# A change to a kernel

A Trainium2 kernel in Tile for eight cores. Each change is traced through the code before it is run; then its result is given, and at the end why.

## The inputs

From the reference program:

~~~python
kernel_name = 'mk_sandwich_d1_jaxref_r8_b0f2b5'
~~~

The reference program's inputs, by name, type and shape, before any split over the cores:

~~~text
L0_attn_x: bfloat16 [8, 256, 256]
L0_attn_Wq: bfloat16 [256, 256]
L0_attn_Wk: bfloat16 [256, 64]
L0_attn_Wv: bfloat16 [256, 64]
L0_attn_Wo: bfloat16 [256, 256]
L0_attn_b_out: bfloat16 [256]
L0_ffn_w_router: bfloat16 [8, 256]
L0_ffn_wg: bfloat16 [8, 640, 256]
L0_ffn_wu: bfloat16 [8, 640, 256]
L0_ffn_wd: bfloat16 [8, 256, 640]
L0_ffn_sg: bfloat16 [2, 640, 256]
L0_ffn_su: bfloat16 [2, 640, 256]
L0_ffn_sd: bfloat16 [2, 256, 640]
~~~

## The kernel

This version passes the check below.

~~~python
import numpy as np
import concourse.bass as bass
from concourse import mybir
F32 = mybir.dt.float32
BF = mybir.dt.bfloat16
H16 = mybir.dt.float16
ACT = mybir.ActivationFunctionType
ALU = mybir.AluOpType
AX = mybir.AxisListType
T, D, NH, NG, HD = 256, 256, 32, 8, 8
E, I = 8, 640
PMAX = 60000.0
FALLBACK = True
SCALE = 1.0 / np.sqrt(8.0)
NEG = -1.0e30
def input_shard_spec():
    return {"L0_attn_x": (("core_a", "core_b", "hbm"), None, None)}
def _consts():
    h = np.zeros((128, 1664), np.float32)
    h[:, 0:128] = np.eye(128)
    inv = 1.0 / 10000.0 ** (np.arange(0, HD, 2, dtype=np.float32) / HD)
    fr = np.outer(np.arange(T, dtype=np.float32), inv)
    p = np.arange(128)
    h[:, 128:128 + T] = np.cos(fr).T[p % 4]
    h[:, 128 + T:128 + 2 * T] = np.sin(fr).T[p % 4] * np.where(p % 8 < 4, -1.0, 1.0)[:, None]
    for k in range(4):
        h[:, 640 + 128 * k:768 + 128 * k] = ((p % 32) // 8 == k)[:, None]
        h[:, 1152 + 128 * k:1280 + 128 * k] = (p // 32 == k)[:, None]
    sel = np.zeros((128, 4, 128), np.float32)
    for j in range(4):
        for g in range(4):
            for d in range(8):
                sel[32 * g + 8 * j + d, j, 32 * g + d] = 1.0
    f = np.zeros((128, 142), np.float32)
    f[:, 0:128] = np.eye(128)
    for k in range(4):
        f[:, 128 + k] = (p % 32) // 8 == k
    f[:, 132] = p % 32 != 8
    f[:, 133] = -1.0 * (p % 32 == 8)
    for k in range(4):
        f[:, 134 + k] = p // 32 == k
    for tb in range(2):
        f[:, 138 + tb] = (p + 128 * tb) * 2.0 ** -7 + 2.0 ** -14
    b = np.zeros((128, 256), np.float32)
    b[:, 0:128] = np.where(p[None, :] > p[:, None], NEG, 0.0)
    b[:, 128:] = np.eye(128)
    return h, sel.reshape(128, 512), f, b
def kernel(tc, ins, outs):
    nc = tc.nc
    x_d = ins["L0_attn_x"]
    h_np, sel_np, f_np, b_np = _consts()
    import ml_dtypes
    ch_d = nc.inline_tensor(h_np.astype(np.float16), name="ch16")
    cs_d = nc.inline_tensor(sel_np.astype(np.float16), name="csel")
    cf_d = nc.inline_tensor(f_np, name="cf32")
    cb_d = nc.inline_tensor(b_np.astype(ml_dtypes.bfloat16), name="cbf")
    SYNC = mybir.DependencyInfo(mybir.DependencyClass.Sync, mybir.DependencyReason.DATA)
    with tc.sbuf_pool(name="w", bufs=1) as wp, tc.sbuf_pool(name="wk", bufs=3) as wk, \
            tc.psum_pool(name="ps", bufs=3) as ps:
        BUFS = {"s2": 3, "ms": 1, "pv": 1}
        def P(shape, dt, tag):
            return ps.tile(shape, dt, tag=tag, name=tag, bufs=BUFS[tag])
        def S2():
            return P([128, 2, 512], F32, "s2")
        MANUAL = {mybir.EngineType.PE, mybir.EngineType.Activation, mybir.EngineType.DVE, mybir.EngineType.Pool}
        msched = tc.manual_schedule(engines=MANUAL)
        msched.__enter__()
        res = wp.tile([128, 2, D + 2], BF, name="res")
        wz = wp.tile([128, 512], H16, name="wz")
        nc.vector.memset(wz[:], 0.0)
        wbank = P([128, 512], F32, "pv")
        def warm(n):
            for _ in range(n):
                nc.tensor.matmul(wbank[:], lhsT=wz[:, 0:128], rhs=wz[:], start=True, stop=True, skip_group_check=True)
        x_sb = wp.tile([128, 2, D], BF, name="x_sb")
        wq = wp.tile([128, 2, 256], BF, name="wq")
        wkk = wp.tile([128, 2, 64], BF, name="wkk")
        wv = wp.tile([128, 2, 64], BF, name="wv")
        ch = wp.tile([128, 640], H16, name="ch")
        cm = wp.tile([128, 2, 4, 128], H16, name="cm")
        cf = wp.tile([128, f_np.shape[1]], F32, name="cf")
        cb = wp.tile([128, 256], BF, name="cb")
        cs = wp.tile([128, 4, 128], H16, name="cs")
        wo = wp.tile([128, 2, 256], BF, name="wo")
        bo = wp.tile([1, 256], BF, name="bo")
        wr = wp.tile([8, 256], BF, name="wr")
        nc.sync.dma_start(out=x_sb[:, 0, :], in_=x_d[0, 0:128])
        nc.scalar.dma_start(out=wkk[:], in_=ins["L0_attn_Wk"].rearrange("(k p) c -> p k c", p=128))
        nc.sync.dma_start(out=wq[:], in_=ins["L0_attn_Wq"].rearrange("(k p) c -> p k c", p=128))
        nc.scalar.dma_start(out=ch[:], in_=ch_d[:, 0:640])
        nc.sync.dma_start(out=x_sb[:, 1, :], in_=x_d[0, 128:256])
        nc.scalar.dma_start(out=cm[:].rearrange("p a j t -> p (a j t)"), in_=ch_d[:, 640:1664])
        nc.sync.dma_start(out=wv[:], in_=ins["L0_attn_Wv"].rearrange("(k p) c -> p k c", p=128))
        def late_loads():
            nc.gpsimd.dma_start(out=wo[:], in_=ins["L0_attn_Wo"].rearrange("(k p) c -> p k c", p=128))
            nc.gpsimd.dma_start(out=bo[:], in_=ins["L0_attn_b_out"].rearrange("(o c) -> o c", o=1))
            nc.gpsimd.dma_start(out=cf[:], in_=cf_d[:, :])
            nc.gpsimd.dma_start(out=cb[:], in_=cb_d[:, :])
            nc.gpsimd.dma_start(out=wr[:], in_=ins["L0_ffn_w_router"][:, :])
            nc.gpsimd.dma_start(out=cs[:].rearrange("p j m -> p (j m)"), in_=cs_d[:, :])
        identh = ch[:, 0:128]
        cosT = ch[:, 128:128 + T]
        sinT = ch[:, 128 + T:128 + 2 * T]
        ident32 = cf[:, 0:128]
        lo = cf[:, 138:140]
        maskb = cb[:, 0:128]
        identb = cb[:, 128:256]
        nc.scalar.preload_act_table(ACT.Exp)
        nhalf = wp.tile([128, 2], F32, name="nhalf")
        nc.gpsimd.memset(nhalf[:], -0.5)
        econ = wp.tile([128, 8], F32, name="econ")
        nc.gpsimd.memset(econ[:], float(np.exp(1.0)))
        va = wp.tile([128, 2, NG, 9], H16, name="va")
        nc.gpsimd.memset(va[:, :, :, 8:9], 1.0)
        ones = wp.tile([1, 128], BF, name="ones")
        nc.gpsimd.memset(ones[:], 1.0)
        onec = wp.tile([128, 1], BF, name="onec")
        nc.gpsimd.memset(res[:, 0, D:D + 2], 0.0)
        nc.gpsimd.memset(onec[:], 1.0)
        rank = wp.tile([128, 8], F32, name="rank")
        for e in range(8):
            nc.gpsimd.memset(rank[:, e:e + 1], float(8 - e))
        warm(9)
        def ln_stats(src, name):
            mv = wk.tile([128, 2], F32, name=name + "mv")
            ve = wk.tile([128, 1], F32, name=name + "ve")
            rs = wk.tile([128, 1], F32, name=name + "rs")
            st = wk.tile([128, 6], F32, name=name + "st")
            first = nc.vector.bn_stats(out=st[:], in_=src)
            nc.vector.bn_aggr(out=mv[:], in_=st[:])
            nc.vector.tensor_scalar_add(out=ve[:], in0=mv[:, 1:2], scalar1=1e-5)
            nc.gpsimd.tensor_tensor(out=rs[:], in0=ve[:], in1=nhalf[:, 0:1], op=ALU.pow)
            return mv, rs, first
        wqk = wp.tile([128, 2, 2, 2, 256], BF, name="wqk")
        xnT = wp.tile([128, 2, T], H16, name="xnT")
        v1 = wq[:].rearrange("p k (h d) -> p k h d", d=8)
        kv = wkk[:].rearrange("p k (g d) -> p k g d", d=8)
        v2 = wqk[:, :, 1, 0, :].rearrange("p k (h d) -> p k h d", d=8)
        def ln1_apply(b, mv, rs):
            xn = wk.tile([128, D], H16, name="xn")
            nc.vector.tensor_scalar(out=xn[:], in0=x_sb[:, b, :], scalar1=mv[:, 0:1], scalar2=rs[:],
                                    op0=ALU.subtract, op1=ALU.mult)
            return xn
        def ln1_transpose(b, xn):
            tp = P([128, 2, 128], H16, "ms")
            for k in range(2):
                nc.tensor.transpose(tp[:, k, :], xn[:, 128 * k:128 * k + 128], identh)
            nc.scalar.copy(out=xnT[:, :, 128 * b:128 * b + 128], in_=tp[:])
        mv0, rs0, gate = ln_stats(x_sb[:, 0, :], "l1")
        for k in range(2):
            wka = wqk[:, k, 0, 1, :].rearrange("p (g j d) -> p g j d", g=8, j=4)
            wkr = wqk[:, k, 1, 1, :].rearrange("p (g j d) -> p g j d", g=8, j=4)
            nc.vector.tensor_copy(out=wka, in_=kv[:, k].unsqueeze(2).broadcast_to([128, 8, 4, 8]))
            nc.gpsimd.tensor_copy(out=wkr[:, :, :, 0:4], in_=kv[:, k, :, 4:8].unsqueeze(2).broadcast_to([128, 8, 4, 4]))
            nc.gpsimd.tensor_copy(out=wkr[:, :, :, 4:8], in_=kv[:, k, :, 0:4].unsqueeze(2).broadcast_to([128, 8, 4, 4]))
        nc.scalar.copy(out=v2[:, :, :, 0:4], in_=v1[:, :, :, 4:8])
        nc.scalar.copy(out=v2[:, :, :, 4:8], in_=v1[:, :, :, 0:4])
        xn0 = ln1_apply(0, mv0, rs0)
        ln1_transpose(0, xn0)
        warm(2)
        mv1, rs1, _ = ln_stats(x_sb[:, 1, :], "l1")
        xn1 = ln1_apply(1, mv1, rs1)
        late_loads()
        def tload(shape, name, src):
            t_ = wp.tile(shape, BF, name=name)
            i_ = nc.sync.dma_start_transpose(out=t_[:], in_=src)
            tc.add_manual_dep(i_.ins, gate.ins.name, SYNC, reason="weights after the first loads")
            return t_
        ffw = []
        for nm, e2 in [("s", 0)] + [("w", e) for e in range(4)]:
            g = tload([128, 2, 2 * I], f"{nm}g{e2}", ins[f"L0_ffn_{nm}g"][2 * e2:2 * e2 + 2].rearrange("e i h -> (e i) h"))
            u = tload([128, 2, 2 * I], f"{nm}u{e2}", ins[f"L0_ffn_{nm}u"][2 * e2:2 * e2 + 2].rearrange("e i h -> (e i) h"))
            d = tload([128, 5, 2 * D], f"{nm}d{e2}", ins[f"L0_ffn_{nm}d"][2 * e2:2 * e2 + 2].rearrange("e h i -> (e h) i"))
            ffw += [(g, u, d, 0), (g, u, d, 1)]
        qk = wp.tile([128, 2, 2, T], H16, name="qk")
        qbd = wp.tile([128, 2, 4, T], H16, name="qbd")
        kg = wp.tile([128, 2, 4, T], H16, name="kg")
        def project_pe(b):
            tsl = slice(128 * b, 128 * b + 128)
            pr = S2()
            prv = pr[:].rearrange("p a (q c t) -> p a q c t", q=2, c=2)
            for ar in (1, 0):
                for q in range(2):
                    for c in range(2):
                        for k in range(2):
                            w_ = wq[:, k, 128 * c:128 * c + 128] if (ar, q) == (0, 0) else wqk[:, k, ar, q, 128 * c:128 * c + 128]
                            nc.tensor.matmul(prv[:, ar, q, c, :], lhsT=w_, rhs=xnT[:, k, tsl], start=(k == 0), stop=(k == 1))
            return pr
        def rotary(b, pr):
            tsl = slice(128 * b, 128 * b + 128)
            r16 = wk.tile([128, 4, 128], H16, name="r16")
            nc.scalar.copy(out=r16[:], in_=pr[:, 1, :].rearrange("p (a t) -> p a t", a=4))
            t1 = wk.tile([128, 4, 128], H16, name="t1")
            nc.vector.tensor_tensor(out=t1[:], in0=pr[:, 0, :].rearrange("p (a t) -> p a t", a=4),
                                    in1=cosT[:, tsl].unsqueeze(1).broadcast_to([128, 4, 128]), op=ALU.mult)
            t2 = wk.tile([128, 4, 128], H16, name="t2")
            nc.vector.tensor_tensor(out=t2[:], in0=r16[:], in1=sinT[:, tsl].unsqueeze(1).broadcast_to([128, 4, 128]), op=ALU.mult)
            nc.vector.tensor_tensor(out=qk[:, :, :, tsl].rearrange("p q c t -> p (q c) t"), in0=t1[:], in1=t2[:], op=ALU.add)
            for hf in range(2):
                nc.vector.tensor_tensor(out=kg[:, hf, :, tsl], in0=qk[:, 1, hf, tsl].unsqueeze(1).broadcast_to([128, 4, 128]),
                                        in1=cm[:, 1], op=ALU.mult)
                nc.vector.tensor_tensor(out=qbd[:, hf, :, tsl], in0=qk[:, 0, hf, tsl].unsqueeze(1).broadcast_to([128, 4, 128]),
                                        in1=cm[:, 0], op=ALU.mult)
        def project_v(b):
            tsl = slice(128 * b, 128 * b + 128)
            v = P([128, 64], F32, "ms")
            for k in range(2):
                nc.tensor.matmul(v[:], lhsT=xnT[:, k, tsl], rhs=wv[:, k, :], start=(k == 0), stop=(k == 1))
            nc.scalar.copy(out=va[:, b, :, 0:8], in_=v[:].rearrange("p (g d) -> p g d", d=8))
        pr0 = project_pe(0)
        rotary(0, pr0)
        ln1_transpose(1, xn1)
        pr1 = project_pe(1)
        rotary(1, pr1)
        project_v(0)
        project_v(1)
        ctxT = wp.tile([128, 2, T], H16, name="ctxT")
        x1 = wp.tile([128, 2, D], F32, name="x1")
        xfT = wp.tile([128, 2, T], F32, name="xfT")
        xbT = wp.tile([128, 2, T], BF, name="xbT")
        every = wp.tile([128, 2, 8, D + 2], BF, name="every")
        okt = wp.tile([128, 2, NH], BF, name="okt")
        comb = wp.tile([128, 2, 8], F32, name="comb")
        wrT = wp.tile([128, 2, 8], F32, name="wrT")
        acc = wp.tile([128, 2, D], F32, name="acc")
        jobs = [[(0, u // 4, u % 4, 0), (0, (u + 1) // 4, (u + 1) % 4, 0)] for u in range(0, 8, 2)]
        jobs += [[(1, u // 4, u % 4, 0), (1, u // 4, u % 4, 1)] for u in range(8)]
        pts, pvt = {}, {}
        def S(i):
            st = S2()
            for z, (tb, hf, gg, sb) in enumerate(jobs[i]):
                nc.tensor.matmul(st[:, z, :], lhsT=kg[:, hf, gg, 128 * sb:128 * sb + 128],
                                 rhs=qbd[:, hf, :, 128 * tb:128 * tb + 128], start=True, stop=True, skip_group_check=True)
            pt = wk.tile([128, 2, 512], H16, name="pt", bufs=6)
            nc.scalar.activation(out=pt[:], in_=st[:], func=ACT.Exp, scale=float(SCALE))
            z0 = 0 if tb == 0 else 1
            sel = pt[:, z0:2, :].rearrange("p z (j t) -> p (z j) t", j=4)
            nc.gpsimd.affine_select(out=sel, in_=sel, pattern=[[0, 4 * (2 - z0)], [1, 128]], compare_op=ALU.is_ge,
                                    fill=0.0, base=0, channel_multiplier=-1)
            pts[i] = pt
        def V(i):
            pt = pts[i]
            for z, (tb, hf, gg, sb) in enumerate(jobs[i]):
                if sb != tb:
                    continue
                if tb not in pvt:
                    pvt[tb] = P([128, NH, 9], F32, "pv")
                for j in range(4):
                    for s2 in range(tb + 1):
                        nc.tensor.matmul(pvt[tb][:, 16 * hf + 4 * gg + j, :], lhsT=pt[:, s2 if tb else z, 128 * j:128 * j + 128],
                                         rhs=va[:, s2, 4 * hf + gg, :], start=(s2 == 0), stop=(s2 == tb))
        def check(tb, pv):
            hi = wk.tile([128, NH], F32, name="hi")
            nc.vector.tensor_scalar(out=hi[:], in0=pv[:, :, 8], scalar1=PMAX, scalar2=None, op0=ALU.is_le)
            nc.vector.scalar_tensor_tensor(out=okt[:, tb, :], in0=pv[:, :, 8], scalar=lo[:, tb:tb + 1], in1=hi[:],
                                           op0=ALU.is_ge, op1=ALU.mult)
        def post(tb, pv):
            tsl = slice(128 * tb, 128 * tb + 128)
            rc = wk.tile([128, NH], F32, name="rc")
            nc.vector.reciprocal(out=rc[:], in_=pv[:, :, 8])
            ctx = wk.tile([128, NH, 8], H16, name="ctx")
            nc.vector.tensor_tensor(out=ctx[:], in0=pv[:, :, 0:8], in1=rc[:].unsqueeze(2).broadcast_to([128, NH, 8]), op=ALU.mult)
            check(tb, pv)
            yield
            cp = P([128, 2, 128], H16, "ms")
            for k in range(2):
                nc.tensor.transpose(cp[:, k, :], ctx[:].rearrange("p h d -> p (h d)")[:, 128 * k:128 * k + 128], identh)
            nc.vector.tensor_copy(out=ctxT[:, :, tsl], in_=cp[:])
            yield
            ao = P([128, D], F32, "ms")
            nc.tensor.matmul(ao[:], lhsT=ones[:], rhs=bo[:], start=True, stop=False)
            for k in range(2):
                nc.tensor.matmul(ao[:], lhsT=ctxT[:, k, tsl], rhs=wo[:, k, :], start=False, stop=(k == 1))
            mv, rs, _ = ln_stats(ao[:], "l2")
            yield
            an = wk.tile([128, D], F32, name="an")
            nc.vector.tensor_scalar(out=an[:], in0=ao[:], scalar1=mv[:, 0:1], scalar2=rs[:], op0=ALU.subtract, op1=ALU.mult)
            nc.vector.tensor_tensor(out=x1[:, tb, :], in0=an[:], in1=x_sb[:, tb, :], op=ALU.add)
            mv, rs, _ = ln_stats(x1[:, tb, :], "l3")
            yield
            xnf = wk.tile([128, D], F32, name="xnf")
            nc.vector.tensor_scalar(out=xnf[:], in0=x1[:, tb, :], scalar1=mv[:, 0:1], scalar2=rs[:],
                                    op0=ALU.subtract, op1=ALU.mult)
            yield
            xp = P([128, 2, 128], F32, "ms")
            for k in range(2):
                nc.tensor.transpose(xp[:, k, :], xnf[:, 128 * k:128 * k + 128], ident32)
            nc.vector.tensor_copy(out=xbT[:, :, tsl], in_=xp[:])
            nc.vector.tensor_copy(out=xfT[:, :, tsl], in_=xp[:])
            yield
            lg = P([128, 8], F32, "ms")
            for k in range(2):
                nc.tensor.matmul(lg[:], lhsT=xfT[:, k, tsl], rhs=wrT[:, k, :], start=(k == 0), stop=(k == 1))
            nl = wk.tile([128, 8], F32, name="nl")
            nc.vector.tensor_scalar_mul(out=nl[:], in0=lg[:], scalar1=-1.0)
            sc = wk.tile([128, 8], F32, name="sc")
            nc.gpsimd.tensor_tensor(out=sc[:], in0=econ[:], in1=nl[:], op=ALU.pow)
            yield
            nc.vector.tensor_scalar_add(out=sc[:], in0=sc[:], scalar1=1.0)
            nc.vector.reciprocal(out=sc[:], in_=sc[:])
            cur = sc
            sels = []
            for r in range(2):
                mx = wk.tile([128, 1], F32, name="mx")
                nc.vector.reduce_max(out=mx[:], in_=cur[:], axis=AX.X)
                eq = wk.tile([128, 8], F32, name="eq")
                nc.vector.scalar_tensor_tensor(out=eq[:], in0=cur[:], scalar=mx[:], in1=rank[:], op0=ALU.is_equal, op1=ALU.mult)
                k1 = wk.tile([128, 1], F32, name="k1")
                nc.vector.reduce_max(out=k1[:], in_=eq[:], axis=AX.X)
                oh = wk.tile([128, 8], F32, name="oh")
                nc.vector.tensor_scalar(out=oh[:], in0=eq[:], scalar1=k1[:], scalar2=None, op0=ALU.is_equal)
                sels.append((mx, oh))
                if r == 0:
                    cur = wk.tile([128, 8], F32, name="cur2")
                    nc.vector.scalar_tensor_tensor(out=cur[:], in0=oh[:], scalar=-4.0, in1=sc[:], op0=ALU.mult, op1=ALU.add)
                yield
            tot = wk.tile([128, 1], F32, name="tot")
            nc.vector.tensor_tensor(out=tot[:], in0=sels[0][0][:], in1=sels[1][0][:], op=ALU.add)
            nc.vector.reciprocal(out=tot[:], in_=tot[:])
            sel = wk.tile([128, 8], F32, name="sel")
            nc.vector.tensor_tensor(out=sel[:], in0=sels[0][1][:], in1=sels[1][1][:], op=ALU.add)
            nc.vector.scalar_tensor_tensor(out=comb[:, tb, :], in0=sel[:], scalar=tot[:], in1=sc[:], op0=ALU.mult, op1=ALU.mult)
            yield
        def step(g, n=1):
            for _ in range(n):
                next(g, None)
        ORDER = [(0, 0), (1, 0), (2, 0), (0, 1), (1, 1), (2, 1), (3, 0), (4, 0), (3, 1), (4, 1)]
        def ffn(order):
            act = {}
            chunks = [(tb, 2 * p + q, c) for p, tb in order for q in range(2) for c in range(5)]
            pend = []
            seen = []
            def down(tb, n):
                if n == 0:
                    return
                ns = (0, 1) if n == 1 else (n,)
                y = P([128, D], F32, "ms" if len(seen) > 11 and len(seen) % 2 else "pv")
                seen.append(n)
                for m in ns:
                    _, _, dT, q = ffw[m]
                    for c in range(5):
                        nc.tensor.matmul(y[:], lhsT=act[tb, m, c], rhs=dT[:, c, D * q:D * q + D],
                                         start=(m == ns[0] and c == 0), stop=(m == n and c == 4))
                if n == 1:
                    nc.vector.tensor_copy(out=acc[:, tb, :], in_=y[:])
                else:
                    nc.vector.scalar_tensor_tensor(out=acc[:, tb, :], in0=y[:], scalar=comb[:, tb, n - 2:n - 1],
                                                   in1=acc[:, tb, :], op0=ALU.mult, op1=ALU.add)
                if n == 9:
                    final[0](tb)
            for i in range(0, len(chunks), 4):
                gu = S2()
                grp = chunks[i:i + 4]
                for z, (tb, n, c) in enumerate(grp):
                    gT, uT, _, q = ffw[n]
                    for a, w in ((0, gT), (1, uT)):
                        for k in range(2):
                            nc.tensor.matmul(gu[:, a, 128 * z:128 * z + 128], lhsT=w[:, k, I * q + 128 * c:I * q + 128 * c + 128],
                                             rhs=xbT[:, k, 128 * tb:128 * tb + 128], start=(k == 0), stop=(k == 1))
                m = 128 * len(grp)
                s_ = wk.tile([128, 512], BF, name="silu")
                nc.scalar.activation(out=s_[:, 0:m], in_=gu[:, 0, 0:m], func=ACT.Silu)
                a_ = wk.tile([128, 512], BF, name="act", bufs=10)
                nc.vector.tensor_tensor(out=a_[:, 0:m], in0=s_[:, 0:m], in1=gu[:, 1, 0:m], op=ALU.mult)
                for z, key in enumerate(grp):
                    act[key] = a_[:, 128 * z:128 * z + 128]
                if pend:
                    down(*pend.pop(0))
                for tb, n, c in grp:
                    if c == 4:
                        pend.append((tb, n))
                yield
            for key in pend:
                down(*key)
        final = [None]
        def exchange(every, res, f):
            with tc.collective(replica_groups=[list(range(8))], shared_outs=[every[:]], sems=2) as cc:
                def fin(tb):
                    mv, rs, _ = ln_stats(acc[:, tb, :], "l4")
                    fn = wk.tile([128, D], F32, name="fn")
                    nc.vector.tensor_scalar(out=fn[:], in0=acc[:, tb, :], scalar1=mv[:, 0:1], scalar2=rs[:],
                                            op0=ALU.subtract, op1=ALU.mult)
                    nc.vector.tensor_tensor(out=res[:, tb, 0:D], in0=fn[:], in1=x1[:, tb, :], op=ALU.add)
                    cc.remote_dma_broadcast_einops(every[:, tb], res[:, tb, :], remote_sem=cc.sems[tb], repeat="R p f -> S p R f")
                    cc.wait_inc(cc.sems[tb], 16, acquire=[every[:, tb]])
                    nc.sync.dma_start(out=outs[0].rearrange("r (b p) d -> b p r d", p=128)[tb], in_=every[:, tb, :, 0:D])
                final[0] = fin
                for _ in f:
                    pass
        for i in range(4):
            S(i)
        wrp = P([128, 2, 8], BF, "ms")
        for k in range(2):
            nc.tensor.transpose(wrp[:, k, :], wr[:, 128 * k:128 * k + 128], identb[0:8, 0:8])
        nc.vector.tensor_copy(out=wrT[:], in_=wrp[:])
        S(4)
        V(0)
        S(5)
        V(1)
        S(6)
        V(2)
        S(7)
        V(3)
        p0 = post(0, pvt[0])
        step(p0)
        S(8)
        step(p0)
        V(4)
        S(9)
        step(p0)
        V(5)
        S(10)
        V(6)
        step(p0)
        S(11)
        V(7)
        step(p0)
        V(8)
        V(9)
        V(10)
        step(p0)
        f = ffn(ORDER)
        step(f)
        V(11)
        p1 = post(1, pvt[1])
        step(p1)
        step(f)
        step(p0, 2)
        for i in range(14):
            step(p1)
            step(f)
            step(p0, 2)
        okf = wp.tile([128, 1], F32, name="okf")
        nc.vector.reduce_sum(out=okf[:], in_=okt[:].rearrange("p a b -> p (a b)"), axis=AX.X)
        nc.vector.tensor_scalar(out=res[:, 1, D:D + 2], in0=okf[:].broadcast_to([128, 2]), scalar1=float(2 * NH), scalar2=None,
                                op0=ALU.not_equal)
        exchange(every, res, f)
        msched.__exit__(None, None, None)
        anyb = wp.tile([128, 1], BF, name="anyb")
        nc.vector.reduce_max(out=anyb[:], in_=every[:, 1, :, D], axis=AX.X)
        okp = P([1, 1], F32, "ms")
        nc.tensor.matmul(okp[:], lhsT=anyb[:], rhs=onec[:], start=True, stop=True)
        bad = wp.tile([1, 1], mybir.dt.int32, name="bad")
        nc.vector.tensor_copy(out=bad[:], in_=okp[:])
        def safe_attention(tb, kaug, pv):
            tsl = slice(128 * tb, 128 * tb + 128)
            nj = 4 if tb == 0 else 2
            for hf in range(2):
                mt = wp.tile([128, 4, 128], BF, name=f"m{tb}{hf}")
                nc.gpsimd.memset(mt[:], 0.0)
                for gg in range(4):
                    rows = slice(32 * gg, 32 * gg + 32)
                    for j0 in range(0, 4, nj):
                        s_ = S2()[:, 0, :].rearrange("p (j s) -> p j s", j=nj)
                        nc.tensor.matmul(s_[:, :, 128 * tb:128 * tb + 128], lhsT=identb,
                                         rhs=maskb.unsqueeze(1).broadcast_to([128, nj, 128]),
                                         start=True, stop=True, skip_group_check=True)
                        for jj in range(nj):
                            nc.tensor.matmul(s_[:, jj, :], lhsT=qbd[rows, hf, j0 + jj, tsl], rhs=qk[rows, 1, hf, 0:512 // nj],
                                             start=False, stop=True, skip_group_check=True)
                        nc.vector.reduce_max(out=mt[:, j0:j0 + nj, 32 * gg + 8], in_=s_, axis=AX.X)
                rp = P([128, 4, 128], F32, "ms")
                for j in range(4):
                    nc.tensor.matmul(rp[:, j, :], lhsT=cs[:, j, :], rhs=qk[:, 0, hf, tsl], start=True, stop=False)
                    nc.tensor.matmul(rp[:, j, :], lhsT=mt[:, j, :], rhs=identb, start=False, stop=True)
                qa = wk.tile([128, 4, 128], H16, name="qa")
                nc.scalar.copy(out=qa[:], in_=rp[:])
                for gg in range(4):
                    rows = slice(32 * gg, 32 * gg + 32)
                    pts = []
                    for sb in range(tb + 1):
                        st = S2()
                        nc.tensor.matmul(st[:, 0, :], lhsT=kaug[rows, hf, 128 * sb:128 * sb + 128], rhs=qa[rows],
                                         start=True, stop=True)
                        pt = wk.tile([128, 4, 128], H16, name="spt", bufs=6)
                        nc.scalar.activation(out=pt[:], in_=st[:, 0, :].rearrange("p (j t) -> p j t", j=4), func=ACT.Exp, scale=float(SCALE))
                        if sb == tb:
                            nc.gpsimd.affine_select(out=pt[:], in_=pt[:], pattern=[[0, 4], [1, 128]], compare_op=ALU.is_ge,
                                                    fill=0.0, base=0, channel_multiplier=-1)
                        pts.append(pt)
                    for j in range(4):
                        h = 16 * hf + 4 * gg + j
                        for sb in range(tb + 1):
                            nc.tensor.matmul(pv[:, h, :], lhsT=pts[sb][:, j, :], rhs=va[:, sb, 4 * hf + gg, :],
                                             start=(sb == 0), stop=(sb == tb))
        if FALLBACK:
            unsafe = nc.values_load(bad[0:1, 0:1], min_val=0, max_val=128)
            with tc.If(unsafe > 0, preferred_fallthrough_block=False, name="unsafe"):
                kaug = wp.tile([128, 2, T], H16, name="kaug")
                nc.vector.tensor_scalar(out=kaug[:], in0=qk[:, 1], scalar1=cf[:, 132:133], scalar2=cf[:, 133:134],
                                        op0=ALU.mult, op1=ALU.add)
                for tb in range(2):
                    pv = P([128, NH, 9], F32, "pv")
                    safe_attention(tb, kaug, pv)
                    for _ in post(tb, pv):
                        pass
                res2 = wp.tile([128, 2, D + 2], BF, name="res2")
                nc.vector.memset(res2[:, :, D:D + 2], 0.0)
                every2 = wp.tile([128, 2, 8, D + 2], BF, name="every2")
                exchange(every2, res2, ffn(ORDER))
~~~

## The check

Each version is built for the chip and then run in the instruction-level simulator with its race detector on. The run must end, and the outputs must be finite and agree with the reference within bounds. A version can fail by a data race, a semaphore race, a deadlock, NaN or inf, wrong values, a read of memory that it has not written, or a refusal by the build. The simulator fills memory that was never written with NaN and refuses most reads of bytes that still belong to an earlier tile. Tile gives a tile its slot at its first write; tiles of one tag take their slots in the order in which the code first writes them, while other ready work may be reordered; a deadlock over slots is found when the kernel is built.

## Change 1, to the kernel above

~~~diff
--- before.py
+++ after.py
@@ -40,7 +40,7 @@
     for k in range(4):
         f[:, 134 + k] = p // 32 == k
     for tb in range(2):
-        f[:, 138 + tb] = (p + 128 * tb) * 2.0 ** -7 + 2.0 ** -14
+        f[:, 138 + tb] = 1.0 / ((p + 128 * tb) * 2.0 ** -7 + 2.0 ** -14)
     b = np.zeros((128, 256), np.float32)
     b[:, 0:128] = np.where(p[None, :] > p[:, None], NEG, 0.0)
     b[:, 128:] = np.eye(128)
@@ -121,6 +121,10 @@
         for e in range(8):
             nc.gpsimd.memset(rank[:, e:e + 1], float(8 - e))
         warm(9)
+        tri = wp.tile([128, 512], H16, name="tri")
+        nc.gpsimd.memset(tri[:], 1.0)
+        nc.gpsimd.affine_select(out=tri[:], in_=tri[:], pattern=[[0, 4], [1, 128]], compare_op=ALU.is_ge,
+                                fill=0.0, base=0, channel_multiplier=-1)
         def ln_stats(src, name):
             mv = wk.tile([128, 2], F32, name=name + "mv")
             ve = wk.tile([128, 1], F32, name=name + "ve")
@@ -235,6 +239,10 @@
             nc.scalar.activation(out=pt[:], in_=st[:], func=ACT.Exp, scale=float(SCALE))
             z0 = 0 if tb == 0 else 1
             sel = pt[:, z0:2, :].rearrange("p z (j t) -> p (z j) t", j=4)
+            if i in (1, 2, 3):
+                sel = pt[:, 1, :].rearrange("p (j t) -> p j t", j=4)
+                nc.vector.tensor_tensor(out=pt[:, 0, :], in0=pt[:, 0, :], in1=tri[:], op=ALU.mult)
+                z0 = 1
             nc.gpsimd.affine_select(out=sel, in_=sel, pattern=[[0, 4 * (2 - z0)], [1, 128]], compare_op=ALU.is_ge,
                                     fill=0.0, base=0, channel_multiplier=-1)
             pts[i] = pt
@@ -249,18 +257,17 @@
                     for s2 in range(tb + 1):
                         nc.tensor.matmul(pvt[tb][:, 16 * hf + 4 * gg + j, :], lhsT=pt[:, s2 if tb else z, 128 * j:128 * j + 128],
                                          rhs=va[:, s2, 4 * hf + gg, :], start=(s2 == 0), stop=(s2 == tb))
-        def check(tb, pv):
+        def check(tb, rc):
             hi = wk.tile([128, NH], F32, name="hi")
-            nc.vector.tensor_scalar(out=hi[:], in0=pv[:, :, 8], scalar1=PMAX, scalar2=None, op0=ALU.is_le)
-            nc.vector.scalar_tensor_tensor(out=okt[:, tb, :], in0=pv[:, :, 8], scalar=lo[:, tb:tb + 1], in1=hi[:],
-                                           op0=ALU.is_ge, op1=ALU.mult)
+            nc.vector.tensor_scalar(out=hi[:], in0=rc[:], scalar1=1.0 / PMAX, scalar2=None, op0=ALU.is_ge)
+            nc.vector.scalar_tensor_tensor(out=okt[:, tb, :], in0=rc[:], scalar=lo[:, tb:tb + 1], in1=hi[:],
+                                           op0=ALU.is_le, op1=ALU.mult)
         def post(tb, pv):
             tsl = slice(128 * tb, 128 * tb + 128)
             rc = wk.tile([128, NH], F32, name="rc")
             nc.vector.reciprocal(out=rc[:], in_=pv[:, :, 8])
             ctx = wk.tile([128, NH, 8], H16, name="ctx")
             nc.vector.tensor_tensor(out=ctx[:], in0=pv[:, :, 0:8], in1=rc[:].unsqueeze(2).broadcast_to([128, NH, 8]), op=ALU.mult)
-            check(tb, pv)
             yield
             cp = P([128, 2, 128], H16, "ms")
             for k in range(2):
@@ -321,6 +328,7 @@
             nc.vector.tensor_tensor(out=sel[:], in0=sels[0][1][:], in1=sels[1][1][:], op=ALU.add)
             nc.vector.scalar_tensor_tensor(out=comb[:, tb, :], in0=sel[:], scalar=tot[:], in1=sc[:], op0=ALU.mult, op1=ALU.mult)
             yield
+            check(tb, rc)
         def step(g, n=1):
             for _ in range(n):
                 next(g, None)
@@ -417,19 +425,18 @@
         step(p0)
         V(8)
         V(9)
+        idle = S2()
+        for _ in range(3):
+            nc.tensor.matmul(idle[:, 0, :], lhsT=wz[:, 0:128], rhs=wz[:], start=True, stop=True, skip_group_check=True)
         V(10)
         step(p0)
-        f = ffn(ORDER)
-        step(f)
         V(11)
         p1 = post(1, pvt[1])
-        step(p1)
-        step(f)
-        step(p0, 2)
-        for i in range(14):
-            step(p1)
+        f = ffn(ORDER)
+        for n0, n1 in [(0, 1), (1, 1), (0, 1), (1, 1), (2, 1), (1, 1), (0, 1), (0, 1), (0, 1), (0, 1), (0, 1), (0, 1), (0, 1)]:
+            step(p1, n1)
+            step(p0, n0)
             step(f)
-            step(p0, 2)
         okf = wp.tile([128, 1], F32, name="okf")
         nc.vector.reduce_sum(out=okf[:], in_=okt[:].rearrange("p a b -> p (a b)"), axis=AX.X)
         nc.vector.tensor_scalar(out=res[:, 1, D:D + 2], in0=okf[:].broadcast_to([128, 2]), scalar1=float(2 * NH), scalar2=None,
~~~

### Trace

1. The diff, hunk by hunk.
 - `_consts`: columns 138 and 139 of `f` now hold the reciprocal of the old bound. `cf` keeps its 142 columns.
 - After `warm(9)`: new SBUF tile `tri`, [128, 512] H16, built on Pool by a memset and an `affine_select`.
 - `S(i)`: for i in 1, 2, 3, half z=0 of `pt` is masked by a VectorE multiply with `tri`; Pool keeps half z=1.
 - `check` takes `rc` instead of `pv`, with both comparisons reversed.
 - `post`: `check` moves from before the first `yield` to after the last.
 - Main order: new PSUM tile `idle` (tag "s2") with three matmuls; `f` starts after `V(11)`; a table of 13 pairs replaces the loop.

2. Is `check` ever run, now that it sits behind the last `yield`? The yields of `post` are: ctx 1, ctxT 2, l2 3, l3 4, xnf 5, xbT/xfT 6, sc 7, the two selection rounds 8 and 9, comb 10. An eleventh `next` therefore runs `check`. For p0 there are six `step(p0)` calls before the loop (after `p0 = post`, S(8), S(9), V(6), V(7) and V(10)), and the `n0` entries sum to 1+1+2+1 = 5. That makes 11, reached at trip 5. For p1 the `n1` entries are 13 ones, so `check(1)` runs at trip 10 and the last two calls meet `next(g, None)`. Both halves of `okt` precede the `reduce_sum` into `okf`. In the fallback, `for _ in post(tb, pv)` exhausts the generator.

3. Is the reversed test the same test? For positive pv, `pv <= PMAX` becomes `rc >= 1/PMAX`, and `pv >= lo` becomes `rc <= 1/lo`. The smallest old bound is 2^-14, whose reciprocal is 16384, finite in F32. pv = 0 gives rc = inf and fails `is_le`; pv = inf gives 0 and fails `is_ge`; NaN fails both. No other printed use of columns 138:140 exists besides `lo`. Only a value within rounding of a bound could differ.

4. Does `rc` live long enough? Tag "rc" has 3 slots from `wk`. p0 takes one and p1 a second before p0's check at trip 5; no third exists in the main path. The fallback's two come after both checks, and its second waits only on finished readers. Removing the pv reads from `check` shortens the hold on tag "pv": `pvt[0]` ends with the ctx multiply, before V(4) writes `pvt[1]`, and `pvt[1]` ends at trip 0, before the first y of `down`.

5. Does the FFN read `xbT` too early? p0's sixth step writes tb=0 just before V(11), and trip 0 reads it. Chunks 0 to 29 are tb=0; chunk 30 falls in trip 7 (28 to 31). p1 runs step k at trip k-1, so its xbT is written at trip 5.

6. Does `down` read `comb` before it is written? Pend entries: n=0 appended at trip 1, n=1 at trip 2, n=2 at trip 3. Pops: trip 2 returns for n=0, trip 3 does n=1 without comb, trip 4 does (0, 2) and reads `comb[:, 0, 0:1]`. p0's total after each trip's step is 6, 7, 7, 8, 10. Step 10, which writes comb, is issued in trip 4, and `step(p0, n0)` stands before `step(f)`. It lands in time by one statement. For tb=1, n=2 ends at chunk 44 (trip 11), popped no earlier than trip 12, while p1's step 10 is at trip 9.

7. Tag "ms" has one slot; could the interleaving trap it? The only holder across a yield is `ao`, from step 3 to step 4. For p1 those are trips 2 and 3. Between them: `n0` is 0 at trip 2, and `down(0, 0)` returns at once. Trip 3 runs p1 before p0, so `ao` is finished. p0's `lg` (step 7) falls in trip 1, after p1's cp has been copied out. p1's xp and lg, trips 5 and 6, meet no other holder; `down` uses "ms" only once `len(seen) > 11`, and trips 3 to 12 give fewer than 11 calls. No slot cycle appears. The other shared tags: p0's two mx and two oh tiles end at trip 4, p1's begin at trip 7, well inside 3 slots.

8. `idle`: tag "s2" is 3 slots of two banks, so with ms and pv the eight banks stay as they were. In write order it follows S(9), S(10), S(11) and takes S(9)'s slot, whose reader is the exp of S(9), issued earlier on ScalarE. Three [128, 512] F32 matmuls each fill exactly one 2 KiB bank, with `wz` written at the start. Nothing reads `idle`, like `wbank`. Its release waits only on TensorE. The next user of that slot is one of the gu tiles, also first written by TensorE.

9. `tri`: Pool writes 1.0, then zeroes where t - p < 0, which matches the mask in `S`. In and out are [128, 512] while the pattern is [4, 128]; the counts agree at 512 elements. Other calls pass a 3-D view; whether the builder compares ranks is not printed, so nothing can rest on it. Nothing reads `tri` before S(1). Growth is 1,024 bytes per partition, small.

10. The split mask in `S`: i = 1, 2, 3 are all tb=0 jobs, so both halves need masking. VectorE writes `pt[:, 0, :]`, Pool writes `pt[:, 1, :]`, with z0 = 1 giving pattern [[0, 4], [1, 128]] over a [128, 4, 128] view. S(0) keeps both halves on Pool. For all four the printed result is the same mask. Ordering after the exp and before the V matmuls is tracked by tile access. Both SBUF inputs start at partition 0, clear of the two-quadrant hang the Trainium skill describes for VectorE.

11. Does multiplying replace fill safely? An fp16 inf in a masked place times 0 gives NaN, where `affine_select` would write 0. That needs a scaled score above about 11. After layer norm, with 8-wide heads and SCALE 1/sqrt(8), ordinary drawn weights stay below that, though the draw is not printed.

12. `final[0]`: n=9 of tb=0 ends at chunk 79, trip 19; the loop runs trips 0 to 12, so `exchange` sets `fin` first. Deferring `f` past V(11) moves Silu work after every main-path Exp; values are unaffected.

13. Weighing: no certain fault. Residual risks are the flat `tri` operand against a two-dimensional pattern, and inf times zero on extreme scores. The riskiest read is `comb` at trip 4, closed by the pair `(2, 1)` with `step(p0, n0)` before `step(f)`. The forecast is that this version passes.

Verdict before the run: it passes the check (chance of passing: 88 in 100).

### Result

The version passed the check.

## Why change 1 passed

A near version read memory that it had not written, or went out of bounds:

~~~text
concourse.bass_interp.WorkerFailure: Worker process crashed during simulation: 1 (exit code 1), 2 (exit code 1), 3 (exit code 1), 4 (exit code 1), 5 (exit code 1), 6 (exit code 1), 7 (exit code 1), 8 (exit code 1)
Worker 1 raised RuntimeError: Attempt to read data for sbuf tensor comb_310 (id: 69) accessed memory that's uninitialized
(The other workers' errors are in this exception's `raised`, and on stderr.)
~~~

From that version to this one:

~~~diff
--- before.py
+++ after.py
@@ -434,5 +434,5 @@
         p1 = post(1, pvt[1])
         f = ffn(ORDER)
-        for n0, n1 in [(0, 1), (1, 1), (0, 1), (1, 1), (1, 1), (1, 1), (1, 1), (0, 1), (0, 1), (0, 1), (0, 1), (0, 1), (0, 1)]:
+        for n0, n1 in [(0, 1), (1, 1), (0, 1), (1, 1), (2, 1), (1, 1), (0, 1), (0, 1), (0, 1), (0, 1), (0, 1), (0, 1), (0, 1)]:
             step(p1, n1)
             step(p0, n0)
~~~

The tightest place is `comb`. `down` takes `scalar=comb[:, tb, n - 2:n - 1]` for n ≥ 2. Chunk 14 ends (tb 0, n=2), so it is appended in trip 3 and popped in trip 4. `post` writes `comb[:, tb, :]` on its tenth step. Six p0 steps precede the table, and the entries 0, 1, 0, 1, 2 bring the count to 10 in trip 4. `step(p0, n0)` stands before `step(f)`, so the write is issued ahead of the read.

The near version has `(1, 1)` in trip 4. Its count is then 9, the second selection round, and step 10 comes only in trip 5. Its run reports a read of `comb_310` that is uninitialized. The message names the tile but not the instruction; in the code only the `scalar_tensor_tensor` of `down` reads `comb`, and its first read is in `down(0, 2)`. The `n0` entries of both tables sum to 5, so only the placement differs.

In the kernel before the change the same read was protected by `step(p0, 2)`: p0 reached step 10 right after trip 2.

The deciding rule comes from the code and the message: code order fixes which write a read sees, and a VectorE read with no earlier write is refused.

On a chip. No chip run of this version is shown, and a pass in the simulator leaves that open.

The trace in hindsight. Step 6 decided it: 6, 7, 7, 8, 10 recounts correctly, and the near run confirms that the trip 4 entry carries the result. Step 12 is false in "moves Silu work after every main-path Exp": before the change `S(11)`, the last main-path Exp, already stood ahead of the first `step(f)`, so no Exp changed sides; V(11) and the first p1 step did. Its count of chunk 79, trip 19 holds. The pass settles step 9's doubt about the flat `tri` operand with a two-dimensional pattern, as far as the build goes. Step 11 rested on a guess about the undisplayed draw; the pass shows only that these inputs raised no NaN that the check caught, and larger scores are not run.

To carry over. When two generators are re-interleaved by a step table, count for each tile which step writes it and which trip first reads it; equal totals do not show that the write comes first.
